# A change to a kernel

A Trainium2 kernel in raw Bass. Each change is traced through the code before it is run; then its result is given, and at the end why.

## The inputs

From the reference program:

~~~python
kernel_name = 'mk_adaln_ffn_d1_seqx_r4_1088e7'
~~~

The reference program's inputs, by name, type and shape:

~~~text
x: float32 [64, 64, 512]
itok_B_0_7: int32 [64]
L0_cond_weights: float32 [8, 64, 64]
L0_ffn_gate_w: float32 [8, 512]
L0_ffn_expert_fc1: float32 [8, 352, 512]
L0_ffn_expert_fc2: float32 [8, 352, 512]
L0_ffn_expert_proj: float32 [8, 512, 352]
L0_ffn_shared_fc1: float32 [1408, 512]
L0_ffn_shared_fc2: float32 [1408, 512]
L0_ffn_shared_proj: float32 [512, 1408]
L0_ffn_shared_gate_w: float32 [1, 512]
~~~

## The kernel

This version passes the check below. Parts that the changes do not touch are left out, as marked.

~~~python
from contextlib import ExitStack
import concourse.bass as bass
from concourse import mybir
ALU = mybir.AluOpType
ACT = mybir.ActivationFunctionType
AX_X = mybir.AxisListType.X
F32 = mybir.dt.float32
F32R = mybir.dt.float32r
BF16 = mybir.dt.bfloat16
I32 = mybir.dt.int32
U32 = mybir.dt.uint32
P = 128
BATCH, CIN, C = 64, 64, 512
DOUT = 64
NSUB = 8
TOKENS = BATCH * DOUT
TILES = TOKENS // P
LEAD = 4
# ... lines 19 to 21 left out
KC = C // P
E = 8
F = 352
FCH = [(0, 128), (128, 128), (256, 96)]
FS = 1408
SCH = FS // P
UP = KC * 2 * P
E_UP = KC * 2 * F
E_DOWN = len(FCH) * C
SHARED_MOST = 6
PARTS = [list(range(0, 5)), list(range(5, 11))]
EARLY = 2
BT = 4
BLOCKS = TILES // BT
BN = BT * P
TS = 256
HALVES = 2 * TOKENS // P + E - 1
WHOLE = 2 * TOKENS // TS
SINGLE = HALVES - 2 * WHOLE
XT = WHOLE + SINGLE
GROUPS = SINGLE - 1
TAIL = 2 + 4 * GROUPS + 2
KEYS = []
for _n in range(XT):
    _g, _c = divmod(_n - 2, 4)
    _s = max(0, min(_g + (_c > 0), SINGLE))
    if _n >= 2 and _n < TAIL and _c == 0:
# ... lines 49 to 52 left out
CHOICES = 2 * TILES
PRODUCTS = 7
P1, P6, P7, P5, P2, P4, P3 = range(PRODUCTS)
LATE = len(PARTS[1])
TEAM = 3
TEAMS = LATE // TEAM
HB = 2 * BN
# ... lines 60 to 65 stand in the diff
CONST = {}
_at = 0
for _name, _n in (("ident", P), ("before", P), ("rev", E * TILES), ("col", P), ("pidx", 1),
                  ("choice_tile", CHOICES), ("thr", THR), ("key", XT), ("single_key", XT)):
    CONST[_name] = (_at, _n)
    _at += _n
NCONST = _at
def build_program(nc, x, subj, cond_w, gates, ew12, ewp, sw12, swp, consts, out):
    xf_dram = nc.dram_tensor("xf_rows", (TOKENS, C), F32, kind="Internal").ap()
    xt_dram = nc.dram_tensor("xf_transposed", (TILES, P, C), F32, kind="Internal").ap()
# ... lines 76 to 82 stand in the diff
    with ctx:
        def sb(name, shape, dt):
            return ctx.enter_context(nc.sbuf_tensor(name, shape, dt))
        def sem(name):
            return ctx.enter_context(nc.semaphore(name))
        cst = sb("cst", [P, NCONST], F32)
        gate_w = sb("gate_w", [P, KC, E + 1], F32)
        subj_sb = sb("subj_sb", [1, BATCH], I32)
# ... lines 91 to 94 left out
        logits = sb("logits", [P, E + 1, TILES], F32)
# ... lines 96 to 101 left out
        maps = sb("maps", [P, NSUB, DOUT], F32)
        wblk = sb("wblk", [P, 4, P], F32)
# ... lines 104 to 106 left out
        x_lo = sb("x_lo", [P, KC, BN], F32R)
# ... lines 108 to 113 left out
        raw12 = sb("raw12", [P, 2 * E_UP], F32)
        rawp = sb("rawp", [P, 2 * E_DOWN], F32)
# ... lines 116 to 118 left out
        maps_hi, maps_lo = (h[:, used, :].rearrange("p (s d) -> p s d", s=NSUB) for h in (h_hi, h_lo))
        blk_hi, blk_lo = (w[:, used * C:(used + 1) * C].rearrange("p (u n) -> p u n", u=4) for w in (wp_hi, wp_lo))
# ... lines 121 to 124 left out
        xt = sb("xt", [P, 2, KC, P], F32)
        xt_in = sb("xt_in", [P, BT, C], F32)
        w_early = sb("w_early", [P, 3 * SLOT], F32R)
        flat3 = lambda a: a[:, :, :].rearrange("p a b -> p (a b)")
# ... lines 129 to 133 left out
        w_slot = [w_early[:, q * SLOT:(q + 1) * SLOT] for q in range(3)] + [
# ... lines 135 to 141 left out
        def late_wp(part, j):
            at = (j + TEAM) % LATE * C
            return (wp_hi, wp_lo)[part][:, at:at + C]
        picked_flat = picked[:, :, :, :].rearrange("p a b c -> p (a b c)")
        rows_flat = flat3(rows)
        x_raw = [xt_in[:, :, :], picked_flat.rearrange("p (r c) -> p r c", r=BT)]
        x11, x21, x12, x22 = (x_raw[t][:, :, k * 2 * P:(k + 1) * 2 * P] for t in range(2) for k in range(2))
        x_t3 = xt[:, :, :, :].rearrange("p u k t -> p u (k t)").rearrange("p u (v n) -> p (u v) n", n=2 * P)
        x_t2, x_t4 = (raw12[:, a:a + HB].rearrange("p (r n) -> p r n", r=BT) for a in (7 * BN, 9 * BN))
        x_t1 = x12
        x_source = {P1: x11, P6: x_t2, P7: x_t3, P5: x_t1, P2: x21, P4: x_t4, P3: x22}
        p1_sb, u2_sb, u3_sb, h1_sb, h2_sb, g1_sb, g2_sb = (raw12[:, q * BN:(q + 1) * BN] for q in range(7))
# ... lines 154 to 162 stand in the diff
            for d in shape:
                n *= d
            words = n if dt != BF16 else n // 2
            a = raw12[0:parts, free_at[0]:free_at[0] + words]
            free_at[0] += words
# ... lines 168 to 172 left out
        top1, top2, tmp, rest, total, scan = (temp(E, TILES) for _ in range(6))
        both_bf = temp(E, TILES, dt=BF16)
# ... lines 175 to 196 left out
        bank_h = [ctx.enter_context(nc.psum_tensor(f"bank_h{i}", [P, 512], F32)) for i in range(4)]
# ... lines 198 to 209 left out
        blk_ready = sem("blk_ready")
        fx_hi = sem("fx_hi")
        fx_lo = sem("fx_lo")
        cond_done = sem("cond_done")
        frow_ready = sem("frow_ready")
        frow_stored = [sem(f"frow_stored{i}") for i in range(4)]
        ft_done = sem("ft_done")
        fxt_stored = [sem(f"fxt_stored{i}") for i in range(2)]
        fxt_ready = sem("fxt_ready")
        routed = sem("routed")
# ... lines 220 to 236 left out
        class Ffn:
            def __init__(self, n):
                self.raw_loaded = [sem(f"{n}_raw{i}") for i in range(6)]
                self.w_hi = sem(f"{n}_w_hi")
                self.w_lo = sem(f"{n}_w_lo")
                self.rows_loaded = [sem(f"{n}_rows{i}") for i in range(1 if n == "s0" else 2)]
                self.x_hi = sem(f"{n}_x_hi")
                self.x_lo = sem(f"{n}_x_lo")
# ... lines 245 to 250 left out
                self.o_kept = sem(f"{n}_o_kept")
        shared = [Ffn("s0")]
        ex = Ffn("ex")
        ex.t_done = sem("ex_t_done")
        single_turned = sem("single_turned")
        res_loaded = sem("res_loaded")
        res_stored = sem("res_stored")
        y_stored = [sem("y_stored0"), sem("y_stored1")]
        picked_in = [sem("picked_in0"), sem("picked_in1")]
        pick_half = sem("pick_half")
# ... lines 261 to 267 stand in the diff
                self.up_stored = sem("late_up_stored")
                self.down_stored = sem("late_down_stored")
                self.w_in = [sem(f"late_w_in{p}") for p in range(PRODUCTS)]
                self.wp_in = [sem(f"late_wp_in{g}") for g in range(TEAMS)]
                self.x_in = [sem(f"late_x_in{t}") for t in range(2)]
                self.x_sums = sem("late_x_sums")
                self.x_hi = sem("late_x_hi")
                self.x_lo = sem("late_x_lo")
                self.p_full = sem("late_p_full")
# ... lines 277 to 281 left out
                self.c12 = sem("late_c12")
# ... lines 283 to 289 left out
                self.o_kept = sem("late_o_kept")
                self.res_in = [sem(f"late_res_in{t}") for t in range(2)]
                self.res_out = [sem(f"late_res_out{t}") for t in range(2)]
        late = Late()
        def at_least(eng, s, value):
            if not isinstance(value, int) or value > 0:
                eng.wait_ge(s, value)
        def all_xf_stored(eng):
            for u in range(4):
                eng.wait_ge(frow_stored[u], 16 * (TILES // 4))
        def all_y_stored(eng):
            for u in range(2):
                eng.wait_ge(y_stored[u], 16 * ((XT + 1 - u) // 2))
# ... lines 303 to 313 left out
        PIECES = KC + len(FCH)
        block = ctx.enter_context(nc.Block())
        @block.sync
        def _(sp):
            def front_load(t, u):
                sp.dma_start(x_tiles[:, u, :], x_rows[bass.ds(t * P, P), :]).then_inc(fx_loaded[u], 16)
            def front_store(t, u):
                sp.wait_ge(frow_ready, t + 1)
                sp.dma_start(xf_dram[bass.ds(t * P, P), :], rows[:, u, :]).then_inc(frow_stored[u], 16)
            def front_store_xt(t, u):
                sp.wait_ge(fxt_ready, t + 1)
                sp.dma_start(xt_dram[bass.ds(t, 1), :, :].rearrange("t p n -> (t p) n"),
                             xt[:, u, :, :].rearrange("p k t -> p (k t)")).then_inc(fxt_stored[u], 16)
            def lead_store(t):
                front_store(t, t)
                sp.wait_ge(fxt_ready, t + 1)
                sp.dma_start(xt_dram[t], xt_in[:, t, :]).then_inc(fxt_stored[t % 2], 16)
            def front_slot(t, k, load, follows=True):
                if follows:
                    front_store_xt(t - 1, (k - 1) % 2)
                if load:
                    sp.wait_ge(cond_done, t + 1)
                    front_load(t + 4, k % 4)
                front_store(t, k % 4)
            sp.dma_start(subj_sb[:, :], subj).then_inc(maps_in, 16)
            for k in range(2):
                sp.dma_start(maps[64 * k:64 * k + 64, :, :], cond_w.rearrange("s c d -> c s d")).then_inc(maps_in, 16)
# ... lines 341 to 344 left out
            def load_raw(n, q):
                f, ch = shared[n], PARTS[n][q]
                sp.dma_start(raw12[:, q * UP:(q + 1) * UP], sw12[ch]).then_inc(f.raw_loaded[q], 16)
                sp.dma_start(rawp[:, q * C:(q + 1) * C], swp[ch]).then_inc(f.raw_loaded[q], 16)
            def load_xt(n, b):
                sp.dma_start(xt_in[:, :, :], xt_dram[bass.ds(b * BT, BT), :, :].rearrange("r p n -> p r n")
                             ).then_inc(shared[n].rows_loaded[0], 16)
# ... lines 352 to 354 left out
            def store_res(n, b):
                sp.wait_ge(shared[n].o_kept, BT * (b + 1))
                sp.dma_start(part_dram[bass.ds(b * BN, BN), :].rearrange("(r p) c -> p r c", p=P),
                             res[:, :, :]).then_inc(res_stored, 16)
            def shared_step(n, b):
                sp.wait_ge(shared[n].x_lo, x_count(n, b))
                load_xt(n, b + 1)
                store_res(n, b)
                sp.wait_ge(res_stored, 16 * (b + 1))
                load_res(n, b + 1)
            def front_step(b, slots):
                first = isinstance(b, int) and b == 0
                for k in range(slots):
                    front_slot(LEAD + SLOTS * b + k, k, slots == SLOTS, not first or k > 0)
                    if k == (4 if first else 1):
                        if first:
                            sp.wait_ge(lead_lo, LEAD)
                        else:
                            sp.wait_ge(shared[0].x_lo, b)
                        if first:
                            sp.wait_ge(routed, LEAD)
                        for u in range(2):
                            sp.wait_ge(fxt_stored[u], 16 * (2 * b + 4))
# ... lines 378 to 381 left out
                sp.wait_ge(res_stored, 16 * (b + 1))
# ... lines 383 to 385 left out
            for t in range(4):
                sp.wait_ge(cond_done, t + 1)
# ... lines 388 to 401 left out
            for u in range(2):
                sp.wait_ge(fxt_stored[u], 16 * (TILES // 2))
            with sp.Fori(FULL + 1, BLOCKS - 1) as b:
                shared_step(0, b)
            def load_expert(i, u):
                e = sp.value_load(tile_expert[0:1, bass.ds(i, 1)], min_val=0, max_val=E - 1)
                sp.dma_start(raw12[:, u * E_UP:(u + 1) * E_UP], ew12[bass.ds(e, 1), :, :].rearrange("e p n -> (e p) n")
                             ).then_inc(ex.raw_loaded[u], 16)
                w = ewp[bass.ds(e, 1), :, :].rearrange("e f c -> (e f) c")
                sp.dma_start(rawp[:, u * E_DOWN:u * E_DOWN + 2 * C].rearrange("p (k c) -> p k c", k=2),
                             w[0:2 * P, :].rearrange("(k p) c -> p k c", p=P)).then_inc(ex.raw_loaded[u], 16)
# ... lines 413 to 444 stand in the diff
                             res[:, 2 * u:2 * u + 2, :]).then_inc(y_stored[u], 16)
            def next_load(i, u):
                sp.wait_ge(ex.w_lo, PIECES * (i + 1))
                load_expert(i + 2, u)
            def whole_step(i, q, u):
                next_load(i, u)
                store_whole(i, q, u)
            def single_and_whole(i, g, q):
                next_load(i, 0)
                next_load(i + 1, 1)
                sp.wait_ge(ex.o_kept, 2 * (i + 1))
                sp.dma_start(slot_dram[bass.ds((2 * WHOLE + g) * P, P), :], res[:, 0, :]).then_inc(y_stored[0], 16)
# ... lines 457 to 502 stand in the diff
                sp.dma_start(out_rows[t * P:(t + 1) * P, :], late_res(r)).then_inc(late.res_out[r // BT], 16)
            for t in range(2):
                sp.wait_ge(late.res_out[t], 16 * (HBLOCKS - 1 + BT))
        @block.gpsimd
        def _(pool):
            nc.gpsimd.memset(wblk[:, :, :], 0.0).then_inc(map_zeroed, 1)
            pool.wait_ge(map_zeroed, 1)
            pool.wait_ge(maps_in, 48)
            def front_maps(t, u):
                at_least(pool, cond_done, t - 3)
                for k in range(2):
                    s = pool.value_load(subj_sb[0:1, bass.ds(2 * t + k, 1)], min_val=0, max_val=NSUB - 1)
                    c = slice(64 * k, 64 * k + 64)
                    nc.gpsimd.tensor_copy(wblk[c, u, c], maps[c, bass.ds(s, 1), :].rearrange("p s d -> p (s d)")
                                          ).then_inc(map_ready, 1)
            for t in range(LEAD):
                front_maps(t, t)
            pool.wait_ge(map_ready, 2 * LEAD)
            nc.gpsimd.memset(wp_hi[:, used * C:(used + 1) * C].bitcast(F32), 0.0).then_inc(map_zeroed, 1)
            nc.gpsimd.memset(wp_lo[:, used * C:(used + 1) * C].bitcast(F32), 0.0).then_inc(map_zeroed, 1)
            nc.gpsimd.tensor_copy(maps_hi[:, :, :], maps[:, :, :]).then_inc(maps_split, 1)
            pool.wait_ge(maps_split, 1)
# ... lines 525 to 593 stand in the diff
                nc.gpsimd.tensor_copy(idx_stage[:, 2 * u:2 * u + blocks], token_of[:, bass.ds(block, blocks)])
                pool.drain()
                for r in range(blocks):
                    s = 2 * u + r
                    pool.indirect_dma_start(rows[:, s, :], None, xf_dram,
                                            bass.IndirectOffsetOnAxis(idx_stage[:, s:s + 1].bitcast(U32), 0),
# ... lines 600 to 602 left out
            with pool.Fori(0, GROUPS) as g:
                gather_rows(2 + 4 * g, 0, 2 * WHOLE + g, 1)
                for c in range(1, 4):
                    gather_rows(2 + 4 * g + c, c % 2, 2 * (1 + 3 * g + c))
            gather_rows(TAIL - 2, 0, HALVES - 1, 1)
            gather_rows(TAIL - 1, 1, 2 * (TAIL - 1 - SINGLE))
            with pool.Fori(0, (XT - 1 - TAIL) // 2) as it:
# ... lines 610 to 628 stand in the diff
                nc.gpsimd.tensor_copy(idx_stage[:, 2 * u:2 * u + 2], slot_of[:, :, t:t + 1].rearrange("p a b -> p (a b)"))
                pool.drain()
                for k in range(2):
                    pool.indirect_dma_start(picks[:, u, k, :], None, slot_dram,
                                            bass.IndirectOffsetOnAxis(idx_stage[:, 2 * u + k:2 * u + k + 1].bitcast(U32), 0),
                                            ).then_inc(picked_in[u], 16)
            pool.wait_ge(ex.rows_loaded[0], 32 * ((XT + 1) // 2) - 16 * SINGLE)
            pool.wait_ge(ex.t_done, 2 * XT)
# ... lines 637 to 644 stand in the diff
            def front_map(t, k, bank):
                pe.wait_ge(fx_loaded[k % 4], 16)
                pe.wait_ge(map_ready, 2 * (t + 1))
                pe.matmul(bank[:, :], wblk[:, k % 4, :], x_tiles[:, k % 4, :], start=True, stop=True).then_inc(cond_done, 1)
            def front_transpose(t, k, c, bank):
                if c == 0:
                    pe.wait_ge(frow_ready, t + 1)
                    if not (isinstance(t, int) and t < LEAD):
                        pe.wait_ge(fxt_ready, t)
                m = pe.transpose(bank[:, c * P:(c + 1) * P], rows[:, k % 4, c * P:(c + 1) * P], ident)
                if c == KC - 1:
                    m.then_inc(ft_done, 1)
            def front_route(t, k, c, bank, source=None):
# ... lines 658 to 662 left out
                if c == KC - 1:
                    m.then_inc(routed, 1)
# ... lines 665 to 677 left out
            def front_slot_map(b, k):
                t = LEAD + SLOTS * b + k
                pe.wait_ge(frow_ready, t)
                pe.wait_ge(blk_ready, 4 * (t - LEAD + 1))
                pe.wait_ge(fx_lo, t - LEAD + 1)
                product(bank_t[0][:, :], (blk_hi[:, k % 4, :], blk_lo[:, k % 4, :]), (fx_hi_at[k % 2], fx_lo_at[k % 2]), True, True
                        ).then_inc(cond_done, 1)
# ... lines 685 to 698 left out
            def first_chunk():
                f = shared[0]
                pe.wait_ge(frow_ready, LEAD)
                pe.wait_ge(f.w_lo, 1)
                for half in range(2):
                    pe.wait_ge(lead_lo, 2 * half + 2)
# ... lines 705 to 720 left out
            def shared_stage1(n, b, between=None, front=0):
                f, chunks = shared[n], len(PARTS[n])
                first = isinstance(b, int) and b == 0
                if not first:
                    pe.wait_ge(f.x_lo, x_count(n, b))
                if first and n == 0:
                    first_chunk()
                for j in range(1 if first and n == 0 else 0, chunks):
                    if isinstance(b, int) and b == 0:
                        pe.wait_ge(f.w_lo, 2 * j + 1)
                    if front:
                        if j == 1:
                            pe.wait_ge(logits_kept, LEAD + SLOTS * b - 2)
# ... lines 734 to 750 left out
            def shared_row(n, b, r, front=0):
                f, chunks = shared[n], len(PARTS[n])
                at_least(pe, f.o_kept, b * BT + r - 1)
                if front and r == 1:
                    pe.wait_ge(logits_kept, LEAD + SLOTS * b + 3)
# ... lines 756 to 792 left out
            def at(steps):
# ... lines 794 to 848 left out
            def whole_step(i, u, loaded, row_tiles=2):
                expert_stage1(i, u)
                pe.wait_ge(ex.rows_loaded[1 - u], loaded)
                expert_stage2(i, u, row_tiles)
# ... lines 853 to 960 left out
        def _(act):
# ... lines 962 to 984 left out
            def split_shared(n, q, part=(0, 1)):
                act.wait_ge(shared[n].raw_loaded[q], 32)
                pieces = list(shared_pieces(n, q))
                for k in part:
                    raw, hi, _ = pieces[k]
# ... lines 990 to 1037 left out
            def split_w(i, u, part):
                pieces = list(expert_pieces(u))
                for k in part:
                    raw, hi, _ = pieces[k]
# ... lines 1042 to 1057 left out
            def whole_step(i, u, it, gate_first=False, row_tiles=2):
                for j in range(3):
                    if gate_first:
                        expert_gate(i, j)
                    if j == 0:
                        w_waits(i + 1, 1 - u, it + 1 + u)
                    split_w(i + 1, 1 - u, (2 * j, 2 * j + 1))
                    if not gate_first:
                        expert_gate(i, j)
                if row_tiles == 1:
                    act.wait_ge(ex.t_done, 2 * (i + 2))
                    copy(one_x_hi[:, :, :], bank_t[0][:, :].rearrange("p (k t) -> p k t", k=KC)).then_inc(ex.x_hi, 2)
                else:
                    for r in range(2):
                        split_x(ex, 2 * (i + 1), r)
                split_w(i + 1, 1 - u, (6,))
                keep_y(i, u, it)
# ... lines 1075 to 1126 left out
            def late_chunk(n):
                jj = n % TEAM
# ... lines 1129 to 1155 left out
        def _(dve):
# ... lines 1157 to 1300 left out
            def rest_x(f, n, r):
                dve.wait_ge(f.x_hi, n + 1)
                c = slice(r * P, (r + 1) * P)
                nc.vector.tensor_tensor(ex_x_lo[:, :, c], bank_t[r % 2][:, :].rearrange("p (k t) -> p k t", k=KC),
                                        ex_x_hi[:, :, c], ALU.subtract).then_inc(f.x_lo, 1)
            def split_shared(n, q, part=(0, 1)):
                pieces = list(shared_pieces(n, q))
                for k in part:
                    raw, hi, lo = pieces[k]
                    dve.wait_ge(shared[n].w_hi, 2 * q + k + n)
                    nc.vector.tensor_tensor(lo, raw, hi, ALU.subtract).then_inc(shared[n].w_lo, 1)
            def rest_xt(n, b):
                dve.wait_ge(shared[n].x_hi, x_count(n, b))
                nc.vector.tensor_tensor(x_lo[:, :, :].rearrange("p k (r t) -> p r k t", r=BT),
                                        xt_in[:, :, :].rearrange("p r (k t) -> p r k t", k=KC),
                                        x_hi[:, :, :].rearrange("p k (r t) -> p r k t", r=BT), ALU.subtract
                                        ).then_inc(shared[n].x_lo, 1)
# ... lines 1318 to 1327 left out
            def row_sum(n, b, r):
                f, t = shared[n], b * BT + r
                dve.wait_ge(f.o_full, t + 1)
                nc.vector.scalar_tensor_tensor(out=res[:, r, :], in0=bank_o[r % 2][:, :], scalar=s_gate[:, bass.ds(t, 1)],
                                               in1=res[:, r, :], op0=ALU.mult, op1=ALU.add).then_inc(f.o_kept, 1)
# ... lines 1333 to 1344 left out
            dve.wait_ge(shared[0].raw_loaded[0], 32)
            raw, hi, lo = next(shared_pieces(0, 0))
            nc.vector.tensor_copy(hi, raw).then_inc(first_w_hi, 1)
            dve.wait_ge(first_w_hi, 1)
            nc.vector.tensor_tensor(lo, raw, hi, ALU.subtract).then_inc(shared[0].w_lo, 1)
            for t0 in range(0, LEAD, 2):
                for t in (t0, t0 + 1):
                    dve.wait_ge(ft_done, t + 1)
                    nc.vector.tensor_copy(xt_in[:, t, :], lead_bank[t][:, :]).then_inc(fxt_ready, 1)
                for t in (t0, t0 + 1):
                    dve.wait_ge(lead_hi, t + 1)
                    c = slice(t * P, (t + 1) * P)
                    nc.vector.tensor_tensor(x_lo[:, :, c], xt_in[:, t, :].rearrange("p (k t) -> p k t", k=KC),
                                            x_hi[:, :, c], ALU.subtract).then_inc(lead_lo, 1)
            split_shared(0, 0, (1,))
            split_shared(0, 1, (0,))
            for t in range(2):
                front_logits(t, bank_h[2 + t])
            split_shared(0, 1, (1,))
            hiddens(0, 0, EARLY, front=SLOTS)
            shared_tail(0, 0, front=SLOTS)
            with dve.Fori(1, FULL) as b:
                hiddens(0, b, front=SLOTS)
                shared_tail(0, b, front=SLOTS)
# ... lines 1369 to 1374 stand in the diff
            link(nc.vector.tensor_copy(ctile_bf[:, :], const("choice_tile")))
            hiddens(0, FULL + 1, between=steps_of({0: route_first, 1: route_second}))
            shared_tail(0, FULL + 1)
            route_weights()
            expert_starts()
# ... lines 1380 to 1388 left out
            def split_w(i, u, part):
                pieces = list(expert_pieces(u))
                for k in part:
                    raw, hi, lo = pieces[k]
                    dve.wait_ge(ex.w_hi, PIECES * i + k + 1)
                    nc.vector.tensor_tensor(lo, raw, hi, ALU.subtract).then_inc(ex.w_lo, 1)
# ... lines 1395 to 1397 left out
            def whole_step(i, u, hidden_first=False, row_tiles=2):
                for j in range(3):
                    if hidden_first:
                        expert_hidden(i, j)
                    split_w(i + 1, 1 - u, (2 * j, 2 * j + 1))
                    if not hidden_first:
                        expert_hidden(i, j)
                if row_tiles == 1:
                    dve.wait_ge(ex.x_hi, 2 * (i + 2))
                    nc.vector.tensor_tensor(one_x_lo[:, :, :], bank_t[0][:, :].rearrange("p (k t) -> p k t", k=KC),
                                            one_x_hi[:, :, :], ALU.subtract).then_inc(ex.x_lo, 2)
                else:
                    for r in range(2):
                        rest_x(ex, 2 * (i + 1) + r, r)
                split_w(i + 1, 1 - u, (6,))
            def single_and_whole(i):
# ... lines 1414 to 1419 left out
                nc.vector.tensor_tensor(h_sb[:, 0:F], bank_h[2][:, 0:F], g_sb[:, 0:F], ALU.mult).then_inc(ex.h_mul, 3)
# ... lines 1421 to 1436 left out
                split_w(i + 2, 0, range(KC, PIECES))
            dve.wait_ge(res_loaded, 16 * BLOCKS)
            for r in range(BT):
# ... lines 1440 to 1442 left out
                row_sum(0, BLOCKS - 1, r)
            split_w(0, 0, range(KC, PIECES))
            whole_step(0, 0, True)
            whole_step(1, 1, row_tiles=1)
            with dve.Fori(0, GROUPS) as g:
                single_and_whole(2 + 4 * g)
# ... lines 1449 to 1457 stand in the diff
                nc.vector.tensor_tensor(lo, x_source[p].rearrange("p r (k t) -> p r k t", k=2), hi, ALU.subtract
                                        ).then_inc(late.x_lo, 1)
            def late_pick(t):
                r = t % HROWS
                if r % BT == 0:
                    dve.wait_ge(late.res_in[r // BT], 16 * (t // HROWS + 1))
                dve.wait_ge(picked_in[t % 2], 32 * (t // 2 + 1))
                for k, done in enumerate((pick_half, picked_used)):
# ... lines 1466 to 1471 stand in the diff
                dve.wait_ge(late.p1_kept, n + 1)
                nc.vector.tensor_tensor(u2_sb, bank_t[1][:, :], p1_sb, ALU.add).then_inc(late.u2, 1)
                dve.wait_ge(late.p_full, at + P7)
                dve.wait_ge(late.u2, n + 1)
                nc.vector.tensor_tensor(u3_sb, bank_h[0][:, :], u2_sb, ALU.add).then_inc(late.u3, 1)
                dve.wait_ge(late.p_full, at + P5)
                dve.wait_ge(late.u3, n + 1)
                nc.vector.tensor_tensor(h2_sb, bank_h[1][:, :], u3_sb, ALU.add).then_inc(late.c22, 1)
                if pick is not None:
                    late_pick(pick)
                dve.wait_ge(late.p_full, at + P4)
                nc.vector.tensor_tensor(h1_sb, u3_sb, bank_h[2][:, :], ALU.subtract).then_inc(late.c21, 1)
# ... lines 1484 to 1493 stand in the diff
                dve.wait_ge(late.h_hi, 2 * n + 2)
                nc.vector.tensor_tensor(late_h[1][:, jj, BN:HB], h2_sb, late_h[0][:, jj, BN:HB], ALU.subtract).then_inc(late.h_lo, 1)
            def late_row(b, g, r):
                t, row = HROWS * b + r, (b * TEAMS + g) * HROWS + r
                if g == 0 and r % BT == 0:
                    dve.wait_ge(late.res_in[r // BT], 16 * (b + 1))
                dve.wait_ge(late.o_full, row + 1)
                at_least(dve, late.o_kept, row - HROWS + 1 if g else 0)
                at_least(dve, picked_used, HROWS * b + r + 1 if g else 0)
                nc.vector.scalar_tensor_tensor(out=late_res(r), in0=bank_o[r % 2][:, :], scalar=s_gate[:, t:t + 1],
# ... lines 1504 to 1509 stand in the diff
            late_x_lo(0, P4)
            late_x_lo(0, P3)
            for b in range(HBLOCKS):
                for j in range(TEAM):
                    late_chunk(b * LATE + j, HROWS * b if j == TEAM - 1 else None)
                for r in range(HROWS):
                    late_row(b, 0, r)
                    if r % 2 == 0:
                        dve.wait_ge(late.o_kept, b * TEAMS * HROWS + r + 1)
# ... lines 1519 to 1524 stand in the diff
                        late_x_lo(b + 1, r)
def constants():
    import numpy as np
    c = {
        "ident": np.eye(P),
        "before": np.triu(np.ones((P, P)), 1),
        "rev": np.tile(np.repeat(E - np.arange(E), TILES), (P, 1)),
        "col": np.tile(np.arange(P), (P, 1)),
        "pidx": np.arange(P)[:, None],
        "choice_tile": np.tile(np.arange(CHOICES) % TILES, (P, 1)),
# ... lines 1535 to 1564 left out
        aps.append(nc.dram_tensor(name, a.shape, mb.dt.from_np(a.dtype), kind="ExternalInput").ap())
# ... lines 1566 to 1569 left out
~~~

## The check

Each version is built for the chip and then run in the instruction-level simulator with its race detector on. The run must end, and the outputs must be finite and agree with the reference within bounds. A version can fail by a data race, a semaphore race, a deadlock, NaN or inf, wrong values, a read of memory that it has not written, or a refusal by the build. The simulator fills memory that was never written with NaN and refuses most reads of bytes that still belong to an earlier tile.

## Change 1, to the kernel above

~~~diff
--- before.py
+++ after.py
@@ -60,6 +60,8 @@
 HROWS = HB // P
 HBLOCKS = TOKENS // HB
 SLOT = 2 * 2 * P
+PREP = TILES - 4 * LATE
+FORM_OF = {P1: 0, P2: 1, P4: 2, P6: 3, P7: 4, P5: 5, P3: 6}
 GRP = 8
 THR = TOKENS // TS
 BIG = -3.0e38
@@ -76,7 +78,7 @@
     part_dram = nc.dram_tensor("partial_rows", (TOKENS, C), F32, kind="Internal").ap()
     slot_dram = nc.dram_tensor("slot_rows", (HALVES * P, C), F32, kind="Internal").ap()
     late_up = nc.dram_tensor("late_up", (LATE, P, PRODUCTS * SLOT), F32, kind="Internal").ap()
-    late_down = nc.dram_tensor("late_down", (2, P, LATE * C), F32, kind="Internal").ap()
+    late_down = nc.dram_tensor("late_down", (P, 2, LATE * C), F32, kind="Internal").ap()
     x_rows = x.rearrange("b j t -> (b j) t")
     out_rows = out.rearrange("b j t -> (b j) t")
     ctx = ExitStack()
@@ -154,9 +156,11 @@
         picks = rows_flat.rearrange("p (u k c) -> p u k c", u=2, k=2)
         def late_res(r):
             return res[:, r, :] if r < BT else rawp[:, (r - BT) * C:(r - BT + 1) * C]
-        raw_up = xt[:, :, :, :].rearrange("p u k t -> p (u k t)").rearrange("p (k h f) -> p k h f", k=KC, h=2)
-        w_sum = [half.rearrange("p (k f) -> p k f", k=2) for half in (
-            flat3(wblk)[:, 0:2 * P], flat3(wblk)[:, 2 * P:4 * P], flat3(maps)[:, 0:2 * P], flat3(maps)[:, 2 * P:4 * P])]
+        raw_up = [r[:, 0:UP].rearrange("p (k h f) -> p k h f", k=KC, h=2) for r in (raw12, rawp)]
+        w_sums = raw12[:, UP:2 * UP].rearrange("p (q k f) -> p q k f", q=4, k=2)
+        w_forms = raw12[:, 2 * UP:2 * UP + PRODUCTS * SLOT].rearrange("p (q s k f) -> p s q k f", q=PRODUCTS, s=2, k=2)
+        down_raw = rawp[:, UP:UP + C]
+        down_forms = rawp[:, UP + C:UP + 3 * C].rearrange("p (s c) -> p s c", s=2)
         free_at = [0]
         def temp(*shape, dt=F32, parts=P):
             n = 1
@@ -261,7 +265,8 @@
         picked_used = sem("picked_used")
         class Late:
             def __init__(self):
-                self.raw_in = sem("late_raw_in")
+                self.raw_in = [sem(f"late_raw_in{u}") for u in range(2)]
+                self.down_in = sem("late_down_in")
                 self.summed = sem("late_summed")
                 self.split_hi = sem("late_split_hi")
                 self.split_lo = sem("late_split_lo")
@@ -413,32 +418,33 @@
                 sp.dma_start(rawp[0:FCH[2][1], u * E_DOWN + 2 * C:(u + 1) * E_DOWN], w[2 * P:F, :]).then_inc(ex.raw_loaded[u], 16)
             sp.wait_ge(routing_done, 1)
             sp.wait_ge(shared[0].w_lo, 2 * len(PARTS[0]))
+            sp.wait_ge(late.split_lo, 4 * LATE)
+            sp.wait_ge(late.up_stored, 16 * LATE)
+            sp.wait_ge(late.down_stored, 16 * LATE)
             load_expert(0, 0)
             load_expert(1, 1)
             store_res(0, BLOCKS - 1)
-            def load_late_x(b):
-                for t in range(2):
-                    sp.dma_start(x_raw[t], xt_dram[HROWS * b + t * BT:HROWS * b + (t + 1) * BT, :, :].rearrange("r p n -> p r n")
-                                 ).then_inc(late.x_in[t], 16)
+            def load_late_x(b, t):
+                sp.dma_start(x_raw[t], xt_dram[HROWS * b + t * BT:HROWS * b + (t + 1) * BT, :, :].rearrange("r p n -> p r n")
+                             ).then_inc(late.x_in[t], 16)
             def load_late_w(j, p):
-                sp.dma_start(w_slot[p].bitcast(F32), late_up[j, :, p * SLOT:(p + 1) * SLOT]).then_inc(late.w_in[p], 16)
+                q = FORM_OF[p]
+                sp.dma_start(w_slot[p].bitcast(F32), late_up[j, :, q * SLOT:(q + 1) * SLOT]).then_inc(late.w_in[p], 16)
             def load_late_wp(g):
                 at = (g + 1) % TEAMS * TEAM * C
                 for part, w in enumerate((wp_hi, wp_lo)):
-                    sp.dma_start(w[:, at:at + TEAM * C].bitcast(F32), late_down[part, :, g * TEAM * C:(g + 1) * TEAM * C]
+                    sp.dma_start(w[:, at:at + TEAM * C].bitcast(F32), late_down[:, part, g * TEAM * C:(g + 1) * TEAM * C]
                                  ).then_inc(late.wp_in[g], 16)
             def half_rows(a, b, t):
                 return a[b * HB + t * BN:b * HB + (t + 1) * BN, :].rearrange("(r p) c -> p r c", p=P)
             res_halves = [res[:, :, :], rawp[:, 0:BN * BT].rearrange("p (r c) -> p r c", r=BT)]
-            def load_late_res(b):
-                for t in range(2):
-                    if b:
-                        sp.wait_ge(late.res_out[t], 16 * b)
-                    sp.dma_start(res_halves[t], half_rows(part_dram, b, t)).then_inc(late.res_in[t], 16)
-            def store_late_res(b):
-                for t in range(2):
-                    sp.wait_ge(late.o_kept, HROWS * (TEAMS * b + TEAMS - 1) + BT * (t + 1))
-                    sp.dma_start(half_rows(out_rows, b, t), res_halves[t]).then_inc(late.res_out[t], 16)
+            def load_late_res(b, t):
+                if b:
+                    sp.wait_ge(late.res_out[t], 16 * b)
+                sp.dma_start(res_halves[t], half_rows(part_dram, b, t)).then_inc(late.res_in[t], 16)
+            def store_late_res(b, t):
+                sp.wait_ge(late.o_kept, HROWS * (TEAMS * b + TEAMS - 1) + BT * (t + 1))
+                sp.dma_start(half_rows(out_rows, b, t), res_halves[t]).then_inc(late.res_out[t], 16)
             def store_whole(i, q, u):
                 sp.wait_ge(ex.o_kept, 2 * (i + 1))
                 sp.dma_start(slot_dram[bass.ds(q * TS, TS), :].rearrange("(r p) c -> p r c", p=P),
@@ -457,46 +463,60 @@
                 store_whole(i + 1, q, 1)
             for u in range(2):
                 whole_step(u, u, u)
-            sp.wait_ge(shared[0].x_lo, BLOCKS - 1)
-            load_late_x(0)
-            sp.wait_ge(late.up_stored, 2 * 16 * LATE)
-            for p in (P1, P6, P7):
-                load_late_w(0, p)
             with sp.Fori(0, GROUPS) as g:
                 single_and_whole(2 + 4 * g, g, 2 + 3 * g)
                 for c in range(2, 4):
                     whole_step(2 + 4 * g + c, 1 + 3 * g + c, c % 2)
             single_and_whole(TAIL - 2, GROUPS, TAIL - 1 - SINGLE)
-            with sp.Fori(0, (XT - 3 - TAIL) // 2) as it:
+            with sp.Fori(0, (XT - 7 - TAIL) // 2) as it:
                 for u in range(2):
                     whole_step(TAIL + 2 * it + u, TAIL - SINGLE + 2 * it + u, u)
-            whole_step(XT - 3, XT - 3 - SINGLE, 0)
+            sp.wait_ge(shared[0].x_lo, BLOCKS - 1)
+            for i in range(XT - 7, XT - 2):
+                whole_step(i, i - SINGLE, i % 2)
+                if i in (XT - 6, XT - 5):
+                    load_late_x(0, i - XT + 6)
+            sp.wait_ge(late.up_stored, 16 * LATE)
+            for p in (P1, P6, P7):
+                load_late_w(0, p)
             store_whole(XT - 2, XT - 2 - SINGLE, 1)
-            sp.wait_ge(late.down_stored, 2 * 16 * LATE)
+            sp.wait_ge(late.down_stored, 16 * LATE)
             load_late_wp(0)
             sp.wait_ge(ex.h_full, 3 * XT)
             for p in (P5, P2, P4, P3):
                 load_late_w(0, p)
             store_whole(XT - 1, XT - 1 - SINGLE, 0)
-            load_late_wp(1)
-            sp.wait_ge(ex.w_lo, PIECES * XT)
-            sp.wait_ge(res_stored, 16 * BLOCKS)
-            all_y_stored(sp)
-            load_late_res(0)
+            def next_chunk(n, products):
+                for p in products:
+                    sp.wait_ge(late.p_full, PRODUCTS * n + p + 1)
+                    load_late_w((n + 1) % LATE, p)
             for b in range(HBLOCKS):
                 for j in range(LATE):
                     n = b * LATE + j
-                    if n + 1 < HBLOCKS * LATE:
-                        for p in range(PRODUCTS):
-                            sp.wait_ge(late.p_full, PRODUCTS * n + p + 1)
-                            load_late_w((j + 1) % LATE, p)
-                    if b and j == 0:
-                        load_late_res(b)
-                    if b + 1 < HBLOCKS and j == 1:
+                    if j == 0:
+                        next_chunk(n, (P1, P6))
+                        if b == 0:
+                            sp.wait_ge(ex.w_lo, PIECES * XT)
+                            sp.wait_ge(res_stored, 16 * BLOCKS)
+                            all_y_stored(sp)
+                            load_late_res(0, 0)
+                        else:
+                            load_late_res(b, 1)
+                        next_chunk(n, range(P7, PRODUCTS))
+                    elif n + 1 < HBLOCKS * LATE:
+                        next_chunk(n, range(PRODUCTS))
+                    if n == 0:
+                        load_late_res(0, 1)
+                    if j == TEAM - 1 and b == 0:
+                        load_late_wp(1)
+                    if j == TEAM - 1 and b + 1 < HBLOCKS:
                         sp.wait_ge(late.x_lo, PRODUCTS * (b + 1))
-                        load_late_x(b + 1)
+                        for t in range(2):
+                            load_late_x(b + 1, t)
                 if b + 1 < HBLOCKS:
-                    store_late_res(b)
+                    store_late_res(b, 0)
+                    load_late_res(b + 1, 0)
+                    store_late_res(b, 1)
             for r in range(HROWS):
                 t = TILES - HROWS + r
                 sp.wait_ge(late.o_kept, HROWS * (TEAMS * HBLOCKS - 1) + r + 1)
@@ -525,69 +545,71 @@
             nc.gpsimd.tensor_tensor(maps_lo[:, :, :], maps[:, :, :], maps_hi[:, :, :], ALU.subtract).then_inc(maps_split, 1)
             pool.wait_ge(maps_split, 2)
             pool.wait_ge(map_zeroed, 3)
-            with pool.Fori(1, TILES // 4) as it:
-                for u in range(4):
-                    t = 4 * it + u
-                    pool.wait_ge(cond_done, t - 3)
-                    for k in range(2):
-                        s = pool.value_load(subj_sb[0:1, bass.ds(2 * t + k, 1)], min_val=0, max_val=NSUB - 1)
-                        c = slice(64 * k, 64 * k + 64)
-                        for block, source in ((blk_hi, maps_hi), (blk_lo, maps_lo)):
-                            nc.gpsimd.tensor_copy(block[c, u, c], source[c, bass.ds(s, 1), :].rearrange("p s d -> p (s d)")
-                                                  ).then_inc(blk_ready, 1)
-            all_xf_stored(pool)
-            pool.wait_ge(ft_done, TILES)
-            pool.wait_ge(routed, TILES)
-            for u in range(2):
-                pool.wait_ge(fxt_stored[u], 16 * (TILES // 2))
             def late_raw(j):
-                nc.gpsimd.dma_start(raw_up.rearrange("p k h f -> p (k h f)"), sw12[PARTS[1][j]]).then_inc(late.raw_in, 16)
-            def late_slot(q, source, n):
-                hi, lo = (rows_flat[:, q * SLOT + part * 2 * P:q * SLOT + (part + 1) * 2 * P].bitcast(F32R).rearrange(
-                    "p (k f) -> p k f", k=2) for part in range(2))
-                nc.gpsimd.tensor_copy(hi, source).then_inc(late.split_hi, 1)
-                pool.wait_ge(late.split_hi, n + 1)
-                nc.gpsimd.tensor_tensor(lo, source, hi, ALU.subtract).then_inc(late.split_lo, 1)
-            def late_weights(j):
-                at, sums = j * (PRODUCTS + 1), 4 * j
-                a11, a12, a21, a22 = (raw_up[:, 2 * k:2 * k + 2, h, :] for h in range(2) for k in range(2))
-                s1, s2, s3, s4 = w_sum
-                pool.wait_ge(late.raw_in, 16 * (2 * j + 1))
-                at_least(pool, late.down_stored, 32 * j)
+                nc.gpsimd.dma_start(raw_up[j % 2].rearrange("p k h f -> p (k h f)"), sw12[PARTS[1][j]]).then_inc(late.raw_in[j % 2], 16)
+            def late_sums(j):
+                sums = 4 * j
+                a11, a12, a21, a22 = (raw_up[j % 2][:, 2 * k:2 * k + 2, h, :] for h in range(2) for k in range(2))
+                s2, s3, s1, s4 = (w_sums[:, q] for q in range(4))
+                pool.wait_ge(late.raw_in[j % 2], 16 * (j // 2 + 1))
+                at_least(pool, late.split_lo, 4 * j - 3)
                 nc.gpsimd.tensor_tensor(s1, a21, a22, ALU.add).then_inc(late.summed, 1)
                 nc.gpsimd.tensor_tensor(s3, a11, a21, ALU.subtract).then_inc(late.summed, 1)
                 pool.wait_ge(late.summed, sums + 1)
                 nc.gpsimd.tensor_tensor(s2, s1, a11, ALU.subtract).then_inc(late.summed, 1)
                 pool.wait_ge(late.summed, sums + 3)
                 nc.gpsimd.tensor_tensor(s4, a12, s2, ALU.subtract).then_inc(late.summed, 1)
-                pool.wait_ge(late.summed, sums + 4)
-                at_least(pool, late.up_stored, 32 * j)
-                for q, source in enumerate((a11, s2, s3, s1)):
-                    late_slot(q, source, at + q)
-                pool.wait_ge(late.split_lo, at + 4)
-                nc.gpsimd.dma_start(late_up[j, :, 0:4 * SLOT], rows_flat[:, :]).then_inc(late.up_stored, 16)
-                pool.wait_ge(late.up_stored, 32 * j + 16)
-                wp_raw = rows_flat[:, 3 * SLOT:4 * SLOT]
-                nc.gpsimd.dma_start(wp_raw, swp[PARTS[1][j]]).then_inc(late.raw_in, 16)
-                for q, source in enumerate((a12, a22, s4)):
-                    late_slot(q, source, at + 4 + q)
-                pool.wait_ge(late.split_lo, at + PRODUCTS)
-                nc.gpsimd.dma_start(late_up[j, :, 4 * SLOT:PRODUCTS * SLOT], rows_flat[:, 0:3 * SLOT]).then_inc(late.up_stored, 16)
-                pool.wait_ge(late.raw_in, 16 * (2 * j + 2))
-                if j + 1 < LATE:
-                    late_raw(j + 1)
-                hi, lo = flat3(wblk).bitcast(F32R), flat3(maps).bitcast(F32R)
-                nc.gpsimd.tensor_copy(hi, wp_raw).then_inc(late.split_hi, 1)
-                pool.wait_ge(late.split_hi, at + PRODUCTS + 1)
-                nc.gpsimd.tensor_tensor(lo, wp_raw, hi, ALU.subtract).then_inc(late.split_lo, 1)
-                pool.wait_ge(late.split_lo, at + PRODUCTS + 1)
-                for part, a in enumerate((wblk, maps)):
-                    nc.gpsimd.dma_start(late_down[part, :, j * C:(j + 1) * C], flat3(a)).then_inc(late.down_stored, 16)
-            late_raw(0)
-            for j in range(LATE):
-                late_weights(j)
-            pool.wait_ge(late.up_stored, 32 * LATE)
-            pool.wait_ge(late.down_stored, 32 * LATE)
+                nc.gpsimd.dma_start(down_raw, swp[PARTS[1][j]]).then_inc(late.down_in, 16)
+            def late_split(hi, lo, source, n):
+                nc.gpsimd.tensor_copy(hi, source).then_inc(late.split_hi, 1)
+                pool.wait_ge(late.split_hi, n + 1)
+                nc.gpsimd.tensor_tensor(lo, source, hi, ALU.subtract).then_inc(late.split_lo, 1)
+            def late_forms(q):
+                return [w_forms[:, part, q].bitcast(F32R) for part in range(2)]
+            def late_split_sums(j):
+                pool.wait_ge(late.summed, 4 * j + 4)
+                at_least(pool, late.up_stored, 16 * j)
+                late_split(*late_forms(slice(3, 7)), w_sums, 4 * j)
+            def late_split_raw(j):
+                late_split(*late_forms(slice(0, 2)), raw_up[j % 2][:, :, 0, :].rearrange("p (q k) f -> p q k f", q=2), 4 * j + 1)
+                late_split(*late_forms(2), raw_up[j % 2][:, 2:4, 1, :], 4 * j + 2)
+                pool.wait_ge(late.split_lo, 4 * j + 3)
+                nc.gpsimd.dma_start(late_up[j], raw12[:, 2 * UP:2 * UP + PRODUCTS * SLOT]).then_inc(late.up_stored, 16)
+                if j + 2 < LATE:
+                    late_raw(j + 2)
+            def late_split_down(j):
+                pool.wait_ge(late.down_in, 16 * (j + 1))
+                at_least(pool, late.down_stored, 16 * j)
+                late_split(*(down_forms[:, part, :].bitcast(F32R) for part in range(2)), down_raw, 4 * j + 3)
+                pool.wait_ge(late.split_lo, 4 * j + 4)
+                nc.gpsimd.dma_start(late_down[:, :, j * C:(j + 1) * C], down_forms).then_inc(late.down_stored, 16)
+            for t in range(LEAD, TILES):
+                j, part = divmod(t - PREP - 1, 4)
+                if j >= 0:
+                    pool.wait_ge(late.summed, 4 * j + 4)
+                    at_least(pool, late.split_lo, 4 * j + (0, 1, 3, 4)[part])
+                pool.wait_ge(cond_done, t - 3)
+                for k in range(2):
+                    s = pool.value_load(subj_sb[0:1, 2 * t + k:2 * t + k + 1], min_val=0, max_val=NSUB - 1)
+                    c = slice(64 * k, 64 * k + 64)
+                    for block, source in ((blk_hi, maps_hi), (blk_lo, maps_lo)):
+                        nc.gpsimd.tensor_copy(block[c, t % 4, c], source[c, bass.ds(s, 1), :].rearrange("p s d -> p (s d)")
+                                              ).then_inc(blk_ready, 1)
+                j, part = divmod(t - PREP, 4)
+                pool.wait_ge(blk_ready, 4 * (t - LEAD + 1))
+                if t == PREP - 1:
+                    pool.wait_ge(shared[0].w_lo, 2 * len(PARTS[0]))
+                    for j in range(2):
+                        late_raw(j)
+                elif t >= PREP and part == 0:
+                    late_sums(j)
+                elif t >= PREP and part == 1:
+                    late_split_sums(j)
+                elif t >= PREP and part == 2:
+                    late_split_raw(j)
+                elif t >= PREP:
+                    late_split_down(j)
+            all_xf_stored(pool)
             pool.wait_ge(routing_done, 1)
             def gather_rows(i, u, block, blocks=2):
                 at_least(pool, ex.t_done, 2 * i - 2)
@@ -610,19 +632,6 @@
                 for u in range(2):
                     gather_rows(TAIL + 2 * it + u, u, 2 * (TAIL - SINGLE + u) + 4 * it)
             gather_rows(XT - 1, 0, 2 * (WHOLE - 1))
-            def late_sums(b):
-                for t in range(2):
-                    pool.wait_ge(late.x_in[t], 16 * (b + 1))
-                at_least(pool, late.x_lo, PRODUCTS * b)
-                nc.gpsimd.tensor_tensor(x_t3, x22, x12, ALU.subtract).then_inc(late.x_sums, 1)
-                pool.wait_ge(late.x_sums, 4 * b + 1)
-                nc.gpsimd.tensor_tensor(x_t1, x12, x11, ALU.subtract).then_inc(late.x_sums, 1)
-                pool.wait_ge(late.x_sums, 4 * b + 2)
-                nc.gpsimd.tensor_tensor(x_t2, x22, x_t1, ALU.subtract).then_inc(late.x_sums, 1)
-                pool.wait_ge(late.x_sums, 4 * b + 3)
-                nc.gpsimd.tensor_tensor(x_t4, x_t2, x21, ALU.subtract).then_inc(late.x_sums, 1)
-            pool.wait_ge(ex.w_lo, PIECES * (XT - 1))
-            late_sums(0)
             def gather_slots(t):
                 u = t % 2
                 at_least(pool, picked_used, t - 1)
@@ -637,8 +646,6 @@
             all_y_stored(pool)
             for b in range(HBLOCKS):
                 for r in range(HROWS):
-                    if r == BT and b + 1 < HBLOCKS:
-                        late_sums(b + 1)
                     gather_slots(HROWS * b + r)
         @block.tensor
         def _(pe):
@@ -1369,6 +1376,7 @@
             hiddens(0, FULL, front=LAST)
             shared_tail(0, FULL, front=LAST)
             dve.wait_ge(consts_in, 16)
+            dve.wait_ge(late.up_stored, 16 * LATE)
             nc.vector.memset(ones_bf[:, :], 1.0)
             nc.vector.tensor_copy(before_bf[:, :], const("before"))
             nc.vector.tensor_copy(col_bf[:, :], const("col"))
@@ -1449,9 +1457,22 @@
                 whole_step(4 + 4 * g, 0)
                 whole_step(5 + 4 * g, 1, row_tiles=1)
             single_and_whole(TAIL - 2)
-            with dve.Fori(TAIL // 2, (XT - 1) // 2) as it:
+            with dve.Fori(TAIL // 2, (XT - 1) // 2 - 2) as it:
                 for u in range(2):
                     whole_step(2 * it + u, u)
+            def late_sum(b, q):
+                out, a, c, op = ((x_t3, x22, x12, ALU.subtract), (x_t1, x12, x11, ALU.subtract),
+                                 (x_t2, x22, x_t1, ALU.subtract), (x_t4, x_t2, x21, ALU.subtract))[q]
+                if q == 0:
+                    for t in range(2):
+                        dve.wait_ge(late.x_in[t], 16 * (b + 1))
+                else:
+                    dve.wait_ge(late.x_sums, 4 * b + q)
+                nc.vector.tensor_tensor(out, a, c, op).then_inc(late.x_sums, 1)
+            for i in range(XT - 5, XT - 1):
+                whole_step(i, i % 2)
+                if i > XT - 5:
+                    late_sum(0, i - XT + 4)
             def late_x_lo(b, p):
                 dve.wait_ge(late.x_hi, PRODUCTS * b + p + 1)
                 hi, lo = (form(part, p).rearrange("p (k r t) -> p r k t", k=2, r=BT) for part in range(2))
@@ -1466,6 +1487,9 @@
                     nc.vector.scalar_tensor_tensor(out=late_res(r), in0=picks[:, t % 2, k, :], scalar=p_top[:, k, t:t + 1],
                                                    in1=late_res(r), op0=ALU.mult, op1=ALU.add).then_inc(done, 1)
                     dve.wait_ge(done, t + 1)
+            def late_c12(n):
+                dve.wait_ge(late.p_full, PRODUCTS * n + P3 + 1)
+                nc.vector.tensor_tensor(g2_sb, bank_h[1][:, :], u2_sb, ALU.add).then_inc(late.c12, 1)
             def late_chunk(n, pick=None):
                 jj, at = n % TEAM, PRODUCTS * n + 1
                 dve.wait_ge(late.p_full, at + P6)
@@ -1484,10 +1508,12 @@
                 dve.wait_ge(late.g1, n + 1)
                 dve.wait_ge(late.c21, n + 1)
                 nc.vector.tensor_tensor(h1_sb, h1_sb, g1_sb, ALU.mult).then_inc(late.h1, 1)
-                dve.wait_ge(late.p_full, at + P3)
-                nc.vector.tensor_tensor(g2_sb, bank_h[1][:, :], u2_sb, ALU.add).then_inc(late.c12, 1)
+                if jj < TEAM - 1:
+                    late_c12(n)
                 dve.wait_ge(late.h_hi, 2 * n + 1)
                 nc.vector.tensor_tensor(late_h[1][:, jj, 0:BN], h1_sb, late_h[0][:, jj, 0:BN], ALU.subtract).then_inc(late.h_lo, 1)
+                if jj == TEAM - 1:
+                    late_c12(n)
                 dve.wait_ge(late.g2, n + 1)
                 dve.wait_ge(late.c22, n + 1)
                 nc.vector.tensor_tensor(h2_sb, h2_sb, g2_sb, ALU.mult).then_inc(late.h2, 1)
@@ -1504,6 +1530,7 @@
                                                in1=late_res(r), op0=ALU.mult, op1=ALU.add).then_inc(late.o_kept, 1)
             late_x_lo(0, P1)
             late_x_lo(0, P6)
+            late_sum(0, 3)
             for j, p in enumerate((P7, P5, P2)):
                 expert_hidden(XT - 1, j)
                 late_x_lo(0, p)
@@ -1519,6 +1546,10 @@
                         late_pick(HROWS * b + 1 + r // 2)
                 for j in range(TEAM):
                     late_chunk(b * LATE + TEAM + j, HROWS * b + HROWS - TEAM + j)
+                    if b + 1 < HBLOCKS:
+                        late_sum(b + 1, j)
+                if b + 1 < HBLOCKS:
+                    late_sum(b + 1, 3)
                 for r in range(HROWS):
                     late_row(b, 1, r)
                     if r < PRODUCTS and b + 1 < HBLOCKS:
~~~

### Trace

1. Hunks in order.
   - Constants `PREP` = 32 − 24 = 8 and `FORM_OF`; `late_down` becomes (P, 2, 3072).
   - Weight preparation moves from `xt`, `wblk`, `maps` and `rows` into `raw12` and `rawp`.
   - Semaphores: two `raw_in`, one `down_in`.
   - sp: three waits before `load_expert`; late loads and stores split per half and moved; late x and weights loaded near XT.
   - pool: preparation interleaved with front tiles 4..31, four tail waits gone, `late_sums` over x gone.
   - dve: a wait on `up_stored`, `late_sum`, last four whole steps unrolled, `late_c12` moved for the last chunk of a team.

2. Space. UP = 1024 and `raw12` has 2·2816 = 5632 words. `w_sums` is 1024..2048 and `w_forms` starts at 2048 with 7·512 = 3584 words, ending exactly at 5632. `rawp` has 3072 words: `raw_up[1]` 0..1024, `down_raw` 1024..1536, `down_forms` 1536..2560. Everything fits, with no overlap inside the preparation.

3. Are the forms where the loads look? In `w_forms`, slot q holds hi then lo, 256 words each. Slots 0 and 1 come from `raw_up[..][:, :, 0, :]`, which is a11 then a12; slot 2 is `[:, 2:4, 1, :]`, a22; slots 3..6 follow `s2, s3, s1, s4`. The old order in product terms was P1 a11, P6 s2, P7 s3, P5 s1, P2 a12, P4 a22, P3 s4. `FORM_OF` gives 0, 3, 4, 5, 1, 2, 6: each matches. `late_down` is stored as [:, :, jC..] and read as [:, part, ..], consistently.

4. Does the preparation overwrite shared raw weights? They occupy `raw12` 0..5120. At t = 7 pool waits `shared[0].w_lo` ≥ 10, all ten pieces, and every lo follows its hi. Before the preparation, nothing else printed reads them. Could this wait deadlock? Pool has already issued blk copies for t = 4..7. The map for t = 8 is the fifth front slot of block 0, and PE chunk 4 itself waits `w_lo` ≥ 9. The exact interleave is in left-out lines; nothing printed puts the t = 8 map ahead of the last split.

5. Pool by hand.
   - j = 0: t = 8 gives sums (`summed` 4); t = 9 the four-sum split (`split_lo` 1); t = 10 the raw splits (2, 3) with the store and `late_raw(2)`; t = 11 the down split (4) and store.
   - j = 1 at t = 12: first `split_lo` ≥ 4 (divmod(3,4) = (0,3)), so `down_raw` is free before its next load. `late_sums` needs `split_lo` ≥ 1, so `w_sums` is free.
   - t = 13 waits `up_stored` ≥ 16 before refilling the forms; t = 15 waits `down_stored` ≥ 16.
   - Raw refills follow `split_lo` ≥ 4j+3; `raw_in[j % 2]` ≥ 16(j//2+1) has one DMA in flight per semaphore.
   - j = 5 uses t = 28..31, ending with `split_lo` 24 and both stored counts 96.
   The Trainium skill says successive Pool instructions do not order the cores. Each dependent pair carries a wait, and these elementwise operations stay in their own partitions.

6. Routing temporaries live in `raw12`. The new `dve.wait_ge(late.up_stored, 16 * LATE)` precedes `ones_bf` and the routing; 96 implies that all sums, raw splits and form stores are finished. Pool needs only `cond_done` up to 28 and its own stores, so dve's wait closes no loop. sp waits `split_lo` 24 and both stored counts before `load_expert`, so expert loads are ordered too.

7. Removed pool waits on `ft_done`, `routed` and `fxt_stored`. Are `rows` still free for the gathers? `all_xf_stored` remains for the sp reads, and `routing_done` follows logits of every tile, hence their transposes. `xt` is next written by `late_sum` x_t3, after `x_in`, which follows sp's `fxt_stored` ≥ 256.

8. Loop trips, XT = 39, TAIL = 28. sp Fori: (39−7−28)//2 = 2, i = 28..31; then 32..36. dve Fori 14..16: i = 28..33; then 34..37. All trips are covered, parity kept. x halves load at i = 33 and 34. dve first waits for them after step 35; sp reaches the second after `o_kept` ≥ 70, expert 34, whose hiddens dve has already done. No cycle.

9. Does `late_sum(0, 2)` hit expert data? x_t2 is `raw12` 3584..4608, in the u = 1 half (2816..5632). Expert 37 is the last there and its split is inside `whole_step(36, 0)`. The sum comes after `whole_step(37, 1)`, which splits expert 38 in the u = 0 half. x_t4 comes later still. x_t3 and x_t1 touch only `xt` and `x12`. The order t3, t1, t2, t4 and the counts of `x_sums` are as before, so readers waiting on counts still get the same sums.

10. Blocks b ≥ 1: sp loads x at j = 2 after `x_lo` ≥ 7(b+1), which covers all readers; dve sums after chunk 6b+3. For b = 0, sp at n = 2 waits `p_full` 21, which PE reaches without those sums. Closed.

11. Residuals. `load_late_res(0, 0)` follows `w_lo` 273, `res_stored` 128 and `all_y_stored`; half 1 into `rawp` follows the same waits. For b ≥ 1, half 0 loads after its store's `res_out` ≥ 16b, half 1 at n = 6b, before `late_pick` of rows 4..7 needs it. `load_late_wp(1)` at n = 2 overwrites the u = 0 weights after `store_whole` of expert 38. Closed.

12. `late_c12` moves behind the wait on `h_hi` ≥ 2n+1 for jj = 2. Could ACT hold back h1's hi copy until g2, which needs c12? ACT's order is left out. h1 needs only g1 and c21, and P3 is the last product, so a copy before g2 is the natural order; nothing printed shows otherwise. This stays a residue of risk.

13. Pool's 56 unrolled `value_load` calls replace a Fori body with eight; the register supply is not shown, though the same call was already unrolled for LEAD.

14. Forecast: every printed path is ordered. The riskiest new access is the forms over `raw12`, closed by `w_lo` ≥ 10 in front and `up_stored` ≥ 96 behind. What remains is the ACT order for c12 and the registers. A pass is the likely result.

Verdict before the run: it passes the check (chance of passing: 76 in 100).

### Result

The version passed the check. It also gave the right result on a Trainium2 chip.

## Why change 1 passed

A near version failed with a data race:

~~~text
RaceCondition: Serialization hazard (Pool instruction with Q7 core 0 reading SBUF partitions 64-79 then Pool instruction with Q7 core 4 reading SBUF partitions 64-79): the earlier instruction is Pool instruction #40 and engine Pool is only synchronized with Pool instructions through #26 when the current instruction issues; two Q7 cores both reading, or both writing, the same 16 SBUF partitions at the same time can corrupt data and hang the Pool engine (seen on trn2 hardware). Make the Pool engine wait for the earlier instruction's completion before it issues the current one.
Earlier instruction:
[cut]
~~~

From that version to this one:

~~~diff
--- before.py
+++ after.py
@@ -419,4 +419,7 @@
             sp.wait_ge(routing_done, 1)
             sp.wait_ge(shared[0].w_lo, 2 * len(PARTS[0]))
+            sp.wait_ge(late.split_lo, 4 * LATE)
+            sp.wait_ge(late.up_stored, 16 * LATE)
+            sp.wait_ge(late.down_stored, 16 * LATE)
             load_expert(0, 0)
             load_expert(1, 1)
@@ -582,4 +585,8 @@
                 nc.gpsimd.dma_start(late_down[:, :, j * C:(j + 1) * C], down_forms).then_inc(late.down_stored, 16)
             for t in range(LEAD, TILES):
+                j, part = divmod(t - PREP - 1, 4)
+                if j >= 0:
+                    pool.wait_ge(late.summed, 4 * j + 4)
+                    at_least(pool, late.split_lo, 4 * j + (0, 1, 3, 4)[part])
                 pool.wait_ge(cond_done, t - 3)
                 for k in range(2):
@@ -590,4 +597,5 @@
                                               ).then_inc(blk_ready, 1)
                 j, part = divmod(t - PREP, 4)
+                pool.wait_ge(blk_ready, 4 * (t - LEAD + 1))
                 if t == PREP - 1:
                     pool.wait_ge(shared[0].w_lo, 2 * len(PARTS[0]))
~~~

The easiest place to break is the Pool queue, where preparation is now interleaved with the block copies. Q7 cores are counted from an operand's start partition. The `k = 1` copies use `c = slice(64 * k, 64 * k + 64)`, so core 0 reads partitions 64-79 there; the preparation operands start at 0 and span all 128, so core 4 reads 64-79. No data dependency links the two, yet the message states that two cores reading the same 16 partitions at once can corrupt data and hang Pool.

`pool.wait_ge(blk_ready, 4 * (t - LEAD + 1))` finishes the copies before preparation: at t = 8 it demands 20, four per tile for t = 4..8. In the other direction, `pool.wait_ge(late.summed, 4 * j + 4)` and `at_least(pool, late.split_lo, 4 * j + (0, 1, 3, 4)[part])` finish preparation before the next copies: summed 4 at t = 9, then split_lo 1, 3 and 4 at t = 10, 11 and 12.

The near version lacked these waits. Its message, core 0 then core 4, fits copies followed by preparation, so the `blk_ready` wait is the one it shows missing. The pair is likely a `k = 1` copy and a preparation instruction; the message cuts their operands. The reverse direction was not run.

The trace in hindsight. The forecast was right, but the deciding Pool hazard was never tested. Step 5 is false in "these elementwise operations stay in their own partitions" as a closing reason: the interleaved `k = 1` copies start at partition 64, so core 0 serves 64-79, which core 4 serves in preparation; such independent pairs need waits too. It credits the split_lo 4 wait only with freeing `down_raw`. Step 6 is false in "Pool needs only `cond_done` up to 28 and its own stores": Pool also waits `shared[0].w_lo` at 10, which dve raises, though no loop follows. Steps 4 and 12 leaned on left-out lines, and step 13 on unknown register supply; the result settles all three for this version.

To carry over. When Pool work at different start partitions is interleaved, map each operand's Q7 cores from its start partition and look for a completion wait in both directions wherever two cores touch the same 16 partitions, even without a data dependency.
